# Semaphores for the input-feature loads of a hand-synchronised two-layer graph-attention kernel

A Trainium2 kernel in raw Bass, reviewed for correctness before it was run.

## The reference

~~~python
import numpy as np
import jax
import jax.numpy as jnp
def _softmax(x, axis=-1):
    return jax.nn.softmax(x, axis=axis)
def _gelu(x):
    return jax.nn.gelu(x, approximate=True)
def _silu(x):
    return jax.nn.silu(x)
def _sigmoid(x):
    return jax.nn.sigmoid(x)
def _layernorm(x, axis=-1, eps=1e-5):
    m = jnp.mean(x, axis=axis, keepdims=True)
    v = jnp.var(x, axis=axis, keepdims=True)
    return (x - m) / jnp.sqrt(v + eps)
def _scatter_add(tgt, idx, src, axis=0):
    return tgt.at[idx].add(src)
def _segment_sum(src, seg, n):
    return jax.ops.segment_sum(src, seg, n)
kernel_name = 'mk_adj_resnorm_d2_adj_512_d1fbb5'
def setup_inputs(seed: int = 0):
    np.random.seed(seed)
    _w = jnp.asarray
    def _rec_inputs():
        import jax
        import jax.numpy as jnp
        _gk = jax.random.key(seed)
        x = -0.0005207 + 1.001 * jax.random.normal(jax.random.fold_in(_gk, 1), (16, 1024, 512), jnp.float32)
        _a = jax.random.bernoulli(jax.random.fold_in(_gk, 2), 0.015625, (16, 1024, 1024))
        adj = _a.astype(jnp.int32)
        return x, adj
    x, adj = _rec_inputs()
    def _L0_gnn_setup():
        import jax, jax.numpy as jnp
        import numpy as np
        NEG_INF = -1e+30
        NEG_SLOPE = 0.2
        key = jax.random.key(seed)
        k1, k2, k3, k4, k5 = jax.random.split(key, 5)
        B, N, D, H = (2, 2048, 512, 8)
        k = D // H
        return {'x': jax.random.normal(k1, (B, N, D), dtype=jnp.float32), 'A': jax.random.randint(k2, (B, N, N), 0, 2, dtype=jnp.int32), 'W_proj': jax.random.normal(k3, (D, D), dtype=jnp.float32) * (1.0 / np.sqrt(D)), 'W_att': jax.random.normal(k4, (H, 2 * k), dtype=jnp.float32) * (1.0 / np.sqrt(2 * k)), 'b_att': jax.random.normal(k5, (H,), dtype=jnp.float32) * 0.01}
    _L0_gnn_all = _L0_gnn_setup()
    _L0_gnn_in = {k: v for k, v in _L0_gnn_all.items() if k in ('W_proj', 'W_att', 'b_att', )}
    del _L0_gnn_all
    def _L1_gnn_setup():
        import jax, jax.numpy as jnp
        import numpy as np
        NEG_INF = -9000000000000000.0
        ALPHA = 0.2
        key = jax.random.key(seed)
        k1, k2, k3, k4, k5 = jax.random.split(key, 5)
        B, N, F_in, F_out, H = (4, 2048, 512, 64, 8)
        x = jax.random.normal(k1, (B, N, F_in), dtype=jnp.float32)
        adj = jax.random.randint(k2, (B, N, N), 0, 2, dtype=jnp.int32)
        W = jax.random.normal(k3, (H, F_in, F_out), dtype=jnp.float32) * (1.0 / np.sqrt(F_in))
        a1 = jax.random.normal(k4, (H, F_out), dtype=jnp.float32) * (1.0 / np.sqrt(2 * F_out))
        a2 = jax.random.normal(k5, (H, F_out), dtype=jnp.float32) * (1.0 / np.sqrt(2 * F_out))
        return {'x': x, 'adj': adj, 'W': W, 'a1': a1, 'a2': a2}
    _L1_gnn_all = _L1_gnn_setup()
    _L1_gnn_in = {k: v for k, v in _L1_gnn_all.items() if k in ('W', 'a1', 'a2', )}
    del _L1_gnn_all
    return {
        "x": x,
        "adj": adj,
        "L0_gnn_W_proj": _L0_gnn_in["W_proj"],
        "L0_gnn_W_att": _L0_gnn_in["W_att"],
        "L0_gnn_b_att": _L0_gnn_in["b_att"],
        "L1_gnn_W": _L1_gnn_in["W"],
        "L1_gnn_a1": _L1_gnn_in["a1"],
        "L1_gnn_a2": _L1_gnn_in["a2"],
    }
def reference(x, adj, L0_gnn_W_proj, L0_gnn_W_att, L0_gnn_b_att, L1_gnn_W, L1_gnn_a1, L1_gnn_a2):
    import jax
    import jax.numpy as jnp
    def _L0_gnn_ref(x, A, W_proj, W_att, b_att):
        import jax, jax.numpy as jnp
        import numpy as np
        NEG_INF = -1e+30
        NEG_SLOPE = 0.2
        B, N, _ = x.shape
        H, two_k = W_att.shape
        k = two_k // 2
        xp = jnp.einsum('bnd,do->bno', x, W_proj)
        xh = xp.reshape(B, N, H, k).transpose(0, 2, 1, 3)
        a_src = jnp.einsum('bhnk,hk->bhn', xh, W_att[:, :k])
        a_dst = jnp.einsum('bhnk,hk->bhn', xh, W_att[:, k:])
        scores = a_src[:, :, :, None] + a_dst[:, :, None, :] + b_att[None, :, None, None]
        scores = jax.nn.leaky_relu(scores, negative_slope=NEG_SLOPE)
        mask = (A > 0)[:, None, :, :]
        scores = jnp.where(mask, scores, NEG_INF)
        att = jax.nn.softmax(scores, axis=-1)
        out = jax.nn.relu(jnp.einsum('bhij,bhjk->bhik', att, xh))
        return out.transpose(0, 2, 1, 3).reshape(B, N, H * k)
    def _L1_gnn_ref(x, adj, W, a1, a2):
        import jax, jax.numpy as jnp
        import numpy as np
        NEG_INF = -9000000000000000.0
        ALPHA = 0.2
        h = jnp.einsum('bnf,hfo->bhno', x, W)
        s1 = jnp.einsum('bhno,ho->bhn', h, a1)
        s2 = jnp.einsum('bhno,ho->bhn', h, a2)
        e = jax.nn.leaky_relu(s1[..., :, None] + s2[..., None, :], negative_slope=ALPHA)
        mask = (adj > 0)[:, None, :, :]
        attn = jax.nn.softmax(jnp.where(mask, e, NEG_INF), axis=-1)
        h_prime = jnp.einsum('bhnm,bhmo->bhno', attn, h)
        B, H, N, Fo = h_prime.shape
        return jnp.transpose(h_prime, (0, 2, 1, 3)).reshape(B, N, H * Fo)
    x = _layernorm(x + _L0_gnn_ref(x, adj, L0_gnn_W_proj, L0_gnn_W_att, L0_gnn_b_att), axis=-1)
    x = _layernorm(x + _L1_gnn_ref(x, adj, L1_gnn_W, L1_gnn_a1, L1_gnn_a2), axis=-1)
    return x
_drawn_inputs = setup_inputs
def setup_inputs(seed=0):
    import zlib
    import numpy as np
    out = dict(_drawn_inputs(seed))
    spreads = {}
    factors = {'L0_gnn_b_att': 64.0}
    for name, (base, spread) in spreads.items():
        noise = np.random.default_rng([zlib.crc32(name.encode()), seed]).standard_normal(out[name].shape)
        drawn = base * np.exp(spread * noise) if base else spread * noise
        out[name] = jnp.asarray(drawn.astype(out[name].dtype))
    for name, factor in factors.items():
        out[name] = (out[name] * factor).astype(out[name].dtype)
    return out
~~~

## The kernel before

This version failed with a semaphore race:

~~~text
SemaphoreRace: PE (I-10170) waits for semaphore $103 x_in0 >= 16, which can be met by SP (I-64) (incremented it to 16) and also by SP (I-66) (incremented it to 32): on hardware the wait may pass after either.
~~~

~~~python
import numpy as np
import concourse.bass as bass
from concourse import mybir
from contextlib import ExitStack
fp32 = mybir.dt.float32
bf16 = mybir.dt.bfloat16
fp8 = mybir.dt.float8e4
int32 = mybir.dt.int32
ALU = mybir.AluOpType
ACT = mybir.ActivationFunctionType
AX = mybir.AxisListType
P = 128
B, N, D = 16, 1024, 512
H, K = 8, 64
T = N // P
F = D // P
KD = K + 1
PARTS = 3
W3 = PARTS * KD
UNITS = 2 * B
SLOPE = 0.2
EPS = 1e-5
EDGE = 2.0 ** -6
SIGN_TO_EDGE = 4
CHUNK = 2
NCHUNK = T // CHUNK
HALF = T // 2
assert H * K == D
def gat_two_layers(nc, x, adj, W0, att0, b0, W1, a1, a2, ident_in, select_in, out):
    ctx = ExitStack()
    with ctx:
        def sb(name, shape, dt):
            return ctx.enter_context(nc.sbuf_tensor(name, shape, dt))
        def pb(name, shape, dt):
            return ctx.enter_context(nc.psum_tensor(name, shape, dt))
        def sem(name):
            return ctx.enter_context(nc.semaphore(name))
        ident = sb("ident", [P, P], fp32)
        ident_b = sb("ident_b", [P, P], bf16)
        ones = sb("ones", [P, P], fp32)
        select = sb("select", [P, H, P], bf16)
        weight = [sb(f"weight{l}", [P, F, D], fp32) for l in range(2)]
        score_w = [sb(f"score_w{l}", [P, F, 2 * H], fp32) for l in range(2)]
        score_b = sb("score_b", [P, 2, 2 * H], fp32)
        half_neg = sb("half_neg", [P, HALF], fp32)
        xs = [sb(f"xs{p}", [P, T, D], fp32) for p in range(2)]
        mask = [sb(f"mask{p}", [P, T, N], fp8) for p in range(2)]
        adj_rows = sb("adj_rows", [P, 2, N], bf16)
        xT = sb("xT", [P, 2, F, P], fp32)
        h_ones = [sb(f"h_ones{q}", [P, T, H, KD], fp32) for q in range(2)]
        sd = [sb(f"sd{q}", [P, T, 2 * H], fp32) for q in range(2)]
        sT = [sb(f"sT{q}", [P, N], bf16) for q in range(2)]
        s_parts = sb("s_parts", [P, T, P], bf16)
        s_rest = sb("s_rest", [P, T, H], fp32)
        d_max = sb("d_max", [P, P], fp32)
        d_maxT = sb("d_maxT", [P, 1], fp32)
        d_diag = sb("d_diag", [P, H], fp32)
        d_top = sb("d_top", [P, H], fp32)
        zt = sb("zt", [P, T, H], fp32)
        args = sb("args", [P, 4, T, H], fp32)
        uvpq = [sb(f"uvpq{q}", [P, 4, T, H], fp32) for q in range(2)]
        h_sum = sb("h_sum", [P, D], fp32)
        h_mean = [sb(f"h_mean{q}", [P, H, K], fp32) for q in range(2)]
        neg = [sb(f"neg{k}", [P, T, N], fp8) for k in range(2)]
        pos = [sb(f"pos{k}", [P, T, N], fp8) for k in range(2)]
        y = sb("y", [P, 2, T, KD], fp32)
        y_parts = [sb(f"y_parts{k}", [P, 2, T, PARTS, KD], bf16) for k in range(2)]
        sums = [sb(f"sums{k}", [P, T, 2, KD], fp32) for k in range(2)]
        den = [sb(f"den{k}", [P, 3, T], fp32) for k in range(2)]
        o = sb("o", [P, T, D], fp32)
        stats = sb("stats", [P, T, 6], fp32)
        mv = sb("mv", [P, T, 2], fp32)
        rstd = sb("rstd", [P, T], fp32)
        staged = sb("staged", [P, 2, 2, D], fp32)
        s_ps = [pb(f"s_ps{k}", [P, N], fp32) for k in range(2)]
        acc = [pb(f"acc{k}", [P, 512], fp32) for k in range(2)]
        misc = pb("misc", [P, 512], fp32)
        misc_b = misc[:, :].bitcast(bf16).rearrange("p (t n) -> p t n", t=T)
        wide = pb("wide", [P, 512], fp32)
        const_in = sem("const_in")
        w_in = sem("w_in")
        att_in = sem("att_in")
        x_in = [sem(f"x_in{k}") for k in range(2)]
        adj_in = [sem(f"adj_in{k}") for k in range(2)]
        out_stored = [sem(f"out_stored{k}") for k in range(2)]
        setup_dve = sem("setup_dve")
        setup_pool = sem("setup_pool")
        passed = sem("passed")
        s_rows = sem("s_rows")
        attended = sem("attended")
        xT_ps = sem("xT_ps")
        h_ps = sem("h_ps")
        sd_ps = sem("sd_ps")
        mask_ps = sem("mask_ps")
        guard_ps = sem("guard_ps")
        sT_ps = sem("sT_ps")
        mean_ps = sem("mean_ps")
        signed = sem("signed")
        xT_copied = sem("xT_copied")
        h_copied = sem("h_copied")
        exps = sem("exps")
        mean_copied = sem("mean_copied")
        rounded = sem("rounded")
        acc_read = sem("acc_read")
        neg_made = sem("neg_made")
        edges = sem("edges")
        rest = sem("rest")
        sd_copied = sem("sd_copied")
        mask_copied = sem("mask_copied")
        guard = sem("guard")
        sT_made = sem("sT_made")
        sT_copied = sem("sT_copied")
        dens = sem("dens")
        normed = sem("normed")
        applied = sem("applied")
        scaled = sem("scaled")
        combined = sem("combined")
        summed = sem("summed")
        rstds = sem("rstds")
        GUARD = 6
        def wait(eng, s, value):
            if not isinstance(value, int) or value > 0:
                eng.wait_ge(s, value)
        def stand_apart(eng):
            eng.sem_inc(passed, 1)
        def phases(eng, phase):
            phase(-1, 3)
            phase(0, 0)
            loops = B // 2 - 1
            with eng.Fori(0, loops) as i:
                for phi in (1, 2, 3):
                    phase(i, phi)
                phase(i + 1, 0)
            for phi in (1, 2, 3):
                phase(loops, phi)
            phase(loops + 1, 0)
        def parts_of(pair, phi):
            if not isinstance(pair, int):
                return True, True, True
            u = 4 * pair + phi
            return 0 <= u < UNITS, u + 1 < UNITS, u - 1 >= 0
        def next_phase(pair, phi):
            return (pair, phi + 1) if phi < 3 else (pair + 1, 0)
        def prev_phase(pair, phi):
            return (pair, phi - 1) if phi > 0 else (pair - 1, 3)
        def graph_of(pair, phi):
            return 2 * pair + phi % 2
        def mask_graph(pair, phi):
            return graph_of(*next_phase(pair, phi)) if phi in (0, 3) else None
        mask_jobs = {0: (2, 5), 1: (2, 5), 2: (0,), 3: (0,), 4: (0,), 5: (0,)}
        prep_heads = (2, 3, 4, 5)
        def mask_tile(h, it):
            at = [(a, b) for a in sorted(mask_jobs) for b in mask_jobs[a]]
            return at.index((h, it)) if (h, it) in at else None
        def heads_ahead(pair, phi, h):
            attn, prep, _ = parts_of(pair, phi)
            if h < H - 1:
                return (pair, phi, h + 1) if attn else None
            return (*next_phase(pair, phi), 0) if prep else None
        def head_behind(pair, phi, h):
            attn, _, ends = parts_of(pair, phi)
            if h > 0:
                return (pair, phi, h - 1) if attn else None
            return (*prev_phase(pair, phi), H - 1) if ends else None
        def unit(pair, phi):
            return 4 * pair + phi
        block = ctx.enter_context(nc.Block())
        @block.sync
        def _(sp):
            sp.dma_start(ident[:, :], ident_in).then_inc(const_in, 16)
            sp.dma_start(select[:, :, :].bitcast(mybir.dt.uint16), select_in).then_inc(const_in, 16)
            sp.dma_start(weight[0][:, :, :], W0.rearrange("(k p) o -> p k o", p=P)).then_inc(w_in, 16)
            for k in range(F):
                sp.dma_start(weight[1][:, k, :].rearrange("p (h o) -> p h o", h=H),
                             W1[:, k * P:(k + 1) * P, :].rearrange("h p o -> p h o")).then_inc(w_in, 16)
            for n, v in enumerate((att0[:, 0:K], att0[:, K:2 * K], a1, a2)):
                sp.dma_start(o[:, n, :].rearrange("p (h o) -> p h o", h=H),
                             v.rearrange("(a h) o -> a h o", a=1).to_broadcast([P, H, K])).then_inc(att_in, 16)
            sp.dma_start(score_b[:, 0, 0:H], b0.rearrange("(a h) -> a h", a=1).to_broadcast([P, H]))\
              .then_inc(att_in, 16)
            def load_x(g, p, half):
                tiles = slice(half * HALF, (half + 1) * HALF)
                src = x[bass.ds(g, 1)].rearrange("a (t p) d -> p (a t) d", p=P)
                sp.dma_start(xs[p][:, tiles, :], src[:, tiles, :]).then_inc(x_in[half], 16)
            for half in range(2):
                load_x(0, 0, half)
            def phase(pair, phi):
                attn, prep, ends = parts_of(pair, phi)
                done = T * unit(*prev_phase(pair, phi))
                g = graph_of(*prev_phase(pair, phi))
                final = ends and phi in (0, 3)
                for k in range(T // 2):
                    if final:
                        wait(sp, applied, done + 2 * (k + 1))
                        dst = out[bass.ds(g, 1)].rearrange("a (t p) d -> p (a t) d", p=P)
                        sp.dma_start(dst[:, 2 * k:2 * k + 2, :], staged[:, k % 2, :, :])\
                          .then_inc(out_stored[k % 2], 16)
                    if k % 2 == 1 and prep and attn and phi in (0, 3):
                        load_x(mask_graph(pair, phi), (phi + 1) % 2, k // 2)
            phases(sp, phase)
            for k in range(2):
                sp.wait_ge(out_stored[k], 16 * (2 * B + 1))
        @block.gpsimd
        def _(pool):
            def load_adj(g, it):
                src = adj[bass.ds(g, 1)].rearrange("a (t p) j -> p (a t) j", p=P)
                pool.dma_start(adj_rows[:, it % 2, :], src[:, it, :]).then_inc(adj_in[it % 2], 16)
            nc.gpsimd.memset(half_neg[:, :], -0.5).then_inc(setup_pool, 1)
            nc.gpsimd.memset(h_ones[0][:, :, :, K:KD], 1.0).then_inc(setup_pool, 1)
            nc.gpsimd.memset(h_ones[1][:, :, :, K:KD], 1.0).then_inc(setup_pool, 1)
            pool.wait_ge(setup_pool, 3)
            load_adj(0, 0)
            load_adj(0, 1)
            def scale_head(pair, phi, h):
                u, q = unit(pair, phi), phi % 2
                g = H * u + h
                if h == 0:
                    pool.wait_ge(exps, u + 1)
                    pool.wait_ge(h_copied, T * (u + 1))
                for k in range(2):
                    wait(pool, rest, 4 * g - 1 + k)
                    factor = uvpq[q][:, 2 + k, :, h:h + 1].to_broadcast([P, T, KD])
                    nc.gpsimd.tensor_tensor(y[:, k], h_ones[q][:, :, h, :], factor, ALU.mult).then_inc(scaled, 1)
            def combine_head(pair, phi, h):
                u, q = unit(pair, phi), phi % 2
                g = H * u + h
                s, r = sums[h % 2], den[h % 2]
                pool.wait_ge(acc_read, T * (g + 1))
                for k in range(2):
                    factor = uvpq[q][:, k, :, h:h + 1].to_broadcast([P, T, KD])
                    nc.gpsimd.tensor_tensor(s[:, :, k, :], s[:, :, k, :], factor, ALU.mult).then_inc(combined, 1)
                pool.wait_ge(combined, 6 * g + 2)
                nc.gpsimd.tensor_tensor(s[:, :, 0, :], s[:, :, 0, :], s[:, :, 1, :], ALU.add).then_inc(combined, 1)
                oh, fill = o[:, :, h * K:(h + 1) * K], s[:, :, 1, 0:K]
                pool.wait_ge(dens, 3 * g + 3)
                if h == 0:
                    wait(pool, normed, 24 * u)
                    pool.wait_ge(mean_copied, u + 1)
                nc.gpsimd.tensor_tensor(fill, r[:, 0:1, :].rearrange("p a t -> p t a").to_broadcast([P, T, K]),
                                        h_mean[q][:, h:h + 1, :].to_broadcast([P, T, K]), ALU.mult)\
                  .then_inc(combined, 1)
                nc.gpsimd.tensor_tensor(oh, s[:, :, 0, 0:K],
                                        r[:, 2:3, :].rearrange("p a t -> p t a").to_broadcast([P, T, K]), ALU.mult)\
                  .then_inc(combined, 1)
                pool.wait_ge(combined, 6 * g + 5)
                nc.gpsimd.tensor_tensor(oh, oh, fill, ALU.add).then_inc(combined, 1)
            def rstd_half(pair, phi, half):
                u = unit(pair, phi)
                tiles = slice(half * HALF, (half + 1) * HALF)
                wait(pool, normed, 24 * u + 12 * (half + 1))
                stand_apart(pool)
                nc.gpsimd.tensor_scalar(rstd[:, tiles], mv[:, tiles, 1], EPS, None, ALU.add).then_inc(rstds, 1)
                pool.wait_ge(rstds, 4 * u + 2 * half + 1)
                nc.gpsimd.tensor_tensor(rstd[:, tiles], rstd[:, tiles], half_neg[:, :], ALU.pow).then_inc(rstds, 1)
            def sum_tile(pair, phi, t):
                u, q = unit(pair, phi), phi % 2
                if t == 0:
                    return
                pool.wait_ge(h_copied, T * u + t + 1)
                if t == 1:
                    wait(pool, mean_ps, u)
                else:
                    pool.wait_ge(summed, (T - 1) * u + t - 1)
                first = h_ones[q][:, 0, :, 0:K] if t == 1 else h_sum[:, :].rearrange("p (h o) -> p h o", h=H)
                nc.gpsimd.tensor_tensor(h_sum[:, :].rearrange("p (h o) -> p h o", h=H), first,
                                        h_ones[q][:, t, :, 0:K], ALU.add).then_inc(summed, 1)
            def phase(pair, phi):
                attn, prep, ends = parts_of(pair, phi)
                if phi == 1 and not (isinstance(pair, int) and pair == B // 2 - 1):
                    pool.wait_ge(mask_ps, T * (2 * pair + 2))
                    for it in range(2):
                        load_adj(2 * pair + 2, it)
                for h in range(H):
                    ahead, behind = heads_ahead(pair, phi, h), head_behind(pair, phi, h)
                    if ahead:
                        scale_head(*ahead)
                    if behind:
                        combine_head(*behind)
                    if ends and h in (1, 2):
                        rstd_half(*prev_phase(pair, phi), h - 1)
                    if prep and h in prep_heads:
                        for k in range(2):
                            sum_tile(*next_phase(pair, phi), 2 * (h - prep_heads[0]) + k)
                    if prep and phi in (0, 3):
                        g = mask_graph(pair, phi)
                        for it in mask_jobs.get(h, ()):
                            t = mask_tile(h, it)
                            if t < T - 2 or phi == 3:
                                pool.wait_ge(mask_ps, T * g + t + 1)
                                load_adj(g if t < T - 2 else g + 1, (t + 2) % T)
            phases(pool, phase)
        @block.scalar
        def _(act):
            def sign_tile(pair, phi, h, t):
                u, q = unit(pair, phi), phi % 2
                g = H * u + h
                if t == 0:
                    act.wait_ge(s_rows, g + 1)
                    act.wait_ge(sd_copied, T * (u + 1))
                    wait(act, attended, T * (g - 1))
                    stand_apart(act)
                nc.scalar.activation(neg[h % 2][:, t, :], s_ps[h % 2][:, :], ACT.Sign,
                                     bias=sd[q][:, t, H + h:H + h + 1], saturate=False).then_inc(signed, 1)
            def round_part(pair, phi, h, part, k):
                g = H * unit(pair, phi) + h
                if part == 0:
                    act.wait_ge(scaled, 2 * g + k + 1)
                else:
                    act.wait_ge(rest, 4 * g + k + 1)
                nc.scalar.activation(y_parts[h % 2][:, k, :, part, :], y[:, k], ACT.Copy).then_inc(rounded, 1)
            def copy_xT(pair, phi, t):
                n = T * unit(pair, phi) + t
                act.wait_ge(xT_ps, n + 1)
                wait(act, sd_ps, n - 1)
                nc.scalar.activation(xT[:, t % 2], misc[:, :].rearrange("p (k n) -> p k n", k=F), ACT.Copy)\
                  .then_inc(xT_copied, 1)
            def copy_h(pair, phi, t):
                act.wait_ge(h_ps, T * unit(pair, phi) + t + 1)
                nc.scalar.activation(h_ones[phi % 2][:, t, :, 0:K], wide[:, :].rearrange("p (h o) -> p h o", h=H),
                                     ACT.Copy).then_inc(h_copied, 1)
            def phase(pair, phi):
                _, prep, _ = parts_of(pair, phi)
                nxt = next_phase(pair, phi)
                for h in range(H):
                    ahead = heads_ahead(pair, phi, h)
                    for t in range(T):
                        if h == 6 and t == 6 and prep:
                            act.wait_ge(guard, GUARD * (unit(*nxt) + 1))
                            nc.scalar.activation(uvpq[nxt[1] % 2][:, :, :, :], args[:, :, :, :], ACT.Exp)\
                              .then_inc(exps, 1)
                        if ahead:
                            sign_tile(*ahead, t)
                            if t in (1, 2, 4, 6):
                                round_part(*ahead, *{1: (0, 0), 2: (0, 1), 4: (1, 0), 6: (1, 1)}[t])
                        if prep and h in prep_heads and t in (1, 3, 5, 7):
                            tile = 2 * (h - prep_heads[0]) + t // 4
                            (copy_xT if t in (1, 5) else copy_h)(*nxt, tile)
                    if h == 7 and prep:
                        act.wait_ge(mean_ps, unit(*nxt) + 1)
                        nc.scalar.activation(h_mean[nxt[1] % 2][:, :, :],
                                             wide[:, :].rearrange("p (h o) -> p h o", h=H), ACT.Copy,
                                             scale=1.0 / N).then_inc(mean_copied, 1)
            act.wait_ge(setup_pool, 3)
            phases(act, phase)
        @block.vector
        def _(dve):
            chain = [0]
            def link(ins):
                chain[0] += 1
                ins.then_inc(setup_dve, 1)
                dve.wait_ge(setup_dve, chain[0])
            nc.vector.memset(ones[:, :], 1.0)
            for k in range(2):
                nc.vector.memset(staged[:, k, :, :], 0.0).then_inc(out_stored[k], 16)
            nc.vector.memset(d_max[:, :], 0.0)
            nc.vector.memset(s_parts[:, :, :], 0.0)
            link(nc.vector.memset(score_b[:, 1, :], 0.0))
            link(nc.vector.memset(score_b[:, 0, H:2 * H], 0.0))
            dve.wait_ge(const_in, 32)
            link(nc.vector.tensor_copy(ident_b[:, :], ident[:, :]))
            dve.wait_ge(w_in, 16 * (1 + F))
            dve.wait_ge(att_in, 16 * 5)
            for l in range(2):
                for n in range(2):
                    vec = o[:, 2 * l + n, :].rearrange("p (a c) -> p a c", a=1).to_broadcast([P, F, D])
                    tmp = o[:, 4:4 + F, :]
                    link(nc.vector.tensor_tensor(tmp, weight[l][:, :, :], vec, ALU.mult))
                    link(nc.vector.tensor_reduce(score_w[l][:, :, n * H:(n + 1) * H],
                                                 tmp.rearrange("p k (h o) -> p k h o", h=H), AX.X, ALU.add))
            def read_acc(pair, phi, h, it):
                g = H * unit(pair, phi) + h
                dve.wait_ge(attended, T * g + it + 1)
                if it == 0:
                    wait(dve, combined, 6 * (g - 1))
                nc.vector.tensor_reduce(sums[h % 2][:, it],
                                        acc[it % 2][:, 0:2 * W3].rearrange("p (k s c) -> p k c s", k=2, s=PARTS),
                                        AX.X, ALU.add).then_inc(acc_read, 1)
            def make_edges(pair, phi, h, c):
                g = H * unit(pair, phi) + h
                tiles = slice(c * CHUNK, (c + 1) * CHUNK)
                n32, p32, m32 = (b[:, tiles, :].bitcast(int32) for b in (neg[h % 2], pos[h % 2], mask[phi % 2]))
                dve.wait_ge(signed, T * g + CHUNK * (c + 1))
                nc.vector.scalar_tensor_tensor(n32, n32, SIGN_TO_EDGE, m32, ALU.logical_shift_right,
                                               ALU.bitwise_and).then_inc(neg_made, 1)
                dve.wait_ge(neg_made, NCHUNK * g + c + 1)
                nc.vector.tensor_tensor(p32, n32, m32, ALU.bitwise_xor).then_inc(edges, 1)
            def split_y(pair, phi, h, part, k):
                g = H * unit(pair, phi) + h
                yp = y_parts[h % 2]
                dve.wait_ge(rounded, 4 * g + 2 * part + k + 1)
                dst = y[:, k] if part == 0 else yp[:, k, :, 2, :]
                nc.vector.tensor_tensor(dst, y[:, k], yp[:, k, :, part, :], ALU.subtract).then_inc(rest, 1)
            def denominators(pair, phi, h):
                g = H * unit(pair, phi) + h
                s, r = sums[h % 2], den[h % 2]
                dve.wait_ge(combined, 6 * g + 3)
                nc.vector.tensor_scalar(r[:, 0, :], s[:, :, 0, K], 0.0, None, ALU.is_equal).then_inc(dens, 1)
                dve.wait_ge(dens, 3 * g + 1)
                nc.vector.tensor_tensor(r[:, 1, :], s[:, :, 0, K], r[:, 0, :], ALU.add).then_inc(dens, 1)
                dve.wait_ge(dens, 3 * g + 2)
                nc.vector.reciprocal(r[:, 2, :], r[:, 1, :]).then_inc(dens, 1)
            def norm_tile(pair, phi, t):
                u, p = unit(pair, phi), phi % 2
                n = 24 * u + 3 * t
                if t == 0:
                    dve.wait_ge(combined, 6 * H * (u + 1))
                if phi < 2:
                    nc.vector.scalar_tensor_tensor(xs[p][:, t, :], o[:, t, :], 0.0, xs[p][:, t, :], ALU.max, ALU.add)\
                      .then_inc(normed, 1)
                else:
                    nc.vector.tensor_tensor(xs[p][:, t, :], o[:, t, :], xs[p][:, t, :], ALU.add).then_inc(normed, 1)
                dve.wait_ge(normed, n + 1)
                nc.vector.bn_stats(stats[:, t, :], xs[p][:, t, :]).then_inc(normed, 1)
                dve.wait_ge(normed, n + 2)
                stand_apart(dve)
                nc.vector.bn_aggr(mv[:, t, :], stats[:, t, :]).then_inc(normed, 1)
            def apply_tile(pair, phi, t):
                u, p = unit(pair, phi), phi % 2
                dst = xs[p][:, t, :] if phi < 2 else staged[:, t // 2 % 2, t % 2, :]
                if t % HALF == 0:
                    dve.wait_ge(rstds, 4 * u + 2 * (t // HALF + 1))
                if phi >= 2 and t % 2 == 0:
                    wait(dve, out_stored[t // 2 % 2], 16 * (2 * graph_of(pair, phi) + t // 4 + 1))
                nc.vector.tensor_scalar(dst, xs[p][:, t, :], mv[:, t, 0:1], rstd[:, t:t + 1], ALU.subtract, ALU.mult)\
                  .then_inc(applied, 1)
            def copy_sd(pair, phi, t):
                u = unit(pair, phi)
                dve.wait_ge(sd_ps, T * u + t + 1)
                nc.vector.tensor_tensor(sd[phi % 2][:, t, :], misc[:, 0:2 * H], score_b[:, phi // 2, :], ALU.add)\
                  .then_inc(sd_copied, 1)
            def copy_mask(g, p, it):
                dve.wait_ge(mask_ps, T * g + it + 1)
                stand_apart(dve)
                nc.vector.tensor_scalar(mask[p][:, :, it * P:(it + 1) * P], misc_b, 0.0, EDGE, ALU.is_gt, ALU.mult, saturate=False)\
                  .then_inc(mask_copied, 1)
            def guard_a(pair, phi):
                u, q = unit(pair, phi), phi % 2
                s, d = sd[q][:, :, 0:H], sd[q][:, :, H:2 * H]
                dve.wait_ge(sd_copied, T * (u + 1))
                nc.vector.tensor_reduce(d_max[:, 0:H], d.rearrange("p t h -> p h t"), AX.X, ALU.max)\
                  .then_inc(guard, 1)
                nc.vector.tensor_copy(s_parts[:, :, 0:H], s).then_inc(sT_made, 1)
                dve.wait_ge(sT_made, 4 * u + 1)
                nc.vector.tensor_tensor(s_rest[:, :, :], s, s_parts[:, :, 0:H], ALU.subtract).then_inc(sT_made, 1)
                dve.wait_ge(sT_made, 4 * u + 2)
                nc.vector.tensor_copy(s_parts[:, :, H:2 * H], s_rest[:, :, :]).then_inc(sT_made, 1)
                dve.wait_ge(sT_made, 4 * u + 3)
                nc.vector.tensor_tensor(s_parts[:, :, 2 * H:3 * H], s_rest[:, :, :], s_parts[:, :, H:2 * H],
                                        ALU.subtract).then_inc(sT_made, 1)
            def guard_b(pair, phi):
                u = unit(pair, phi)
                dve.wait_ge(guard_ps, 2 * u + 1)
                nc.vector.tensor_reduce(d_maxT[:, :], misc[:, 0:P], AX.X, ALU.max).then_inc(guard, 1)
                dve.wait_ge(guard, GUARD * u + 2)
                nc.vector.tensor_scalar(d_diag[:, :], ident[:, 0:H], d_maxT[:, 0:1], None, ALU.mult)\
                  .then_inc(guard, 1)
            def guard_c(pair, phi):
                u, q = unit(pair, phi), phi % 2
                s, d = sd[q][:, :, 0:H], sd[q][:, :, H:2 * H]
                dve.wait_ge(guard_ps, 2 * u + 2)
                nc.vector.tensor_copy(d_top[:, :], misc[:, 0:H]).then_inc(guard, 1)
                dve.wait_ge(guard, GUARD * u + 4)
                top = d_top[:, :].rearrange("p (a h) -> p a h", a=1).to_broadcast([P, T, H])
                nc.vector.tensor_tensor(args[:, 2], d, top, ALU.subtract)
                nc.vector.tensor_tensor(zt[:, :, :], s, top, ALU.add).then_inc(guard, 1)
                dve.wait_ge(guard, GUARD * u + 5)
                nc.vector.tensor_scalar(args[:, 0], zt[:, :, :], 1.0 - SLOPE, 0.0, ALU.mult, ALU.min)
                nc.vector.tensor_scalar(args[:, 1], zt[:, :, :], SLOPE - 1.0, 0.0, ALU.mult, ALU.min)
                nc.vector.tensor_scalar(args[:, 3], args[:, 2], SLOPE, None, ALU.mult).then_inc(guard, 1)
            def copy_sT(pair, phi):
                dve.wait_ge(sT_ps, unit(pair, phi) + 1)
                nc.vector.tensor_copy(sT[phi % 2][:, :].rearrange("p (t n) -> p t n", t=T), misc_b)\
                  .then_inc(sT_copied, 1)
            def phase(pair, phi):
                attn, prep, ends = parts_of(pair, phi)
                nxt, prv = next_phase(pair, phi), prev_phase(pair, phi)
                for h in range(H):
                    ahead, behind = heads_ahead(pair, phi, h), head_behind(pair, phi, h)
                    for it in range(T):
                        if attn:
                            read_acc(pair, phi, h, it)
                        if prep and phi in (0, 3) and mask_tile(h, it) is not None:
                            copy_mask(mask_graph(pair, phi), (phi + 1) % 2, mask_tile(h, it))
                        if ahead and it in (2, 3, 5, 7):
                            split_y(*ahead, *{2: (0, 0), 3: (0, 1), 5: (1, 0), 7: (1, 1)}[it])
                        if ahead and it % 2 == 1:
                            make_edges(*ahead, it // 2)
                        if behind and it == 6:
                            denominators(*behind)
                        if ends:
                            if h in (1, 2) and it % 2 == 0:
                                norm_tile(*prv, HALF * (h - 1) + it // 2)
                            if h in (2, 3) and it in (1, 3, 5, 7)[:2]:
                                for k in range(2):
                                    apply_tile(*prv, HALF * (h - 2) + it - 1 + k)
                        if prep and h in prep_heads and it in (3, 7):
                            copy_sd(*nxt, 2 * (h - prep_heads[0]) + it // 4)
                        if prep and h == 6:
                            if it == 0:
                                guard_a(*nxt)
                            if it == 2:
                                guard_b(*nxt)
                            if it == 4:
                                guard_c(*nxt)
                            if it == 6:
                                copy_sT(*nxt)
            phases(dve, phase)
        @block.tensor
        def _(pe):
            def rows_of_s(pair, phi, h):
                u, q = unit(pair, phi), phi % 2
                g = H * u + h
                if h == 0:
                    pe.wait_ge(sT_copied, u + 1)
                wait(pe, signed, T * (g - 1))
                for k in range(2):
                    last = nc.tensor.matmul(s_ps[h % 2][:, k * 512:(k + 1) * 512], select[:, h, :],
                                            sT[q][:, k * 512:(k + 1) * 512], start=True, stop=True)
                last.then_inc(s_rows, 1)
            def attend(pair, phi, h, it):
                g = H * unit(pair, phi) + h
                n = T * g + it
                wait(pe, acc_read, n - 1)
                if it == 0:
                    pe.wait_ge(rest, 4 * g + 4)
                stand_apart(pe)
                cols = slice(it * P, (it + 1) * P)
                for k, edge in enumerate((pos[h % 2], neg[h % 2])):
                    for t in range(T):
                        if it == 0 and k == 0 and t % CHUNK == 0:
                            pe.wait_ge(edges, NCHUNK * g + t // CHUNK + 1)
                            stand_apart(pe)
                        last = nc.tensor.matmul(acc[it % 2][:, k * W3:(k + 1) * W3], edge[:, t, cols],
                                                y_parts[h % 2][:, k, t].rearrange("p s c -> p (s c)"),
                                                start=(t == 0), stop=(t == T - 1))
                last.then_inc(attended, 1)
            def transpose_mask(g, it):
                pe.wait_ge(adj_in[it % 2], 16 * (T // 2 * g + it // 2 + 1))
                for t in range(T):
                    last = nc.tensor.transpose(misc_b[:, t, :], adj_rows[:, it % 2, t * P:(t + 1) * P], ident_b[:, :])
                last.then_inc(mask_ps, 1)
            def transpose_x(pair, phi, t):
                u, p = unit(pair, phi), phi % 2
                if phi < 2:
                    if t % HALF == 0:
                        pe.wait_ge(x_in[t // HALF], 16 * (graph_of(pair, phi) + 1))
                else:
                    pe.wait_ge(applied, T * (u - 2) + t + 1)
                for k in range(F):
                    last = nc.tensor.transpose(misc[:, k * P:(k + 1) * P], xs[p][:, t, k * P:(k + 1) * P], ident[:, :])
                last.then_inc(xT_ps, 1)
            def project(pair, phi, t):
                u, l = unit(pair, phi), phi // 2
                n = T * u + t
                pe.wait_ge(xT_copied, n + 1)
                if t == 0:
                    wait(pe, mean_copied, u)
                else:
                    pe.wait_ge(h_copied, n)
                for k in range(F):
                    last = nc.tensor.matmul(wide[:, :], xT[:, t % 2, k, :], weight[l][:, k, :],
                                            start=(k == 0), stop=(k == F - 1))
                last.then_inc(h_ps, 1)
                for k in range(F):
                    last = nc.tensor.matmul(misc[:, 0:2 * H], xT[:, t % 2, k, :], score_w[l][:, k, :],
                                            start=(k == 0), stop=(k == F - 1))
                last.then_inc(sd_ps, 1)
            def phase(pair, phi):
                attn, prep, ends = parts_of(pair, phi)
                nxt = next_phase(pair, phi)
                u = unit(*nxt)
                empty = (sT_copied, u)
                for h in range(H):
                    ahead = heads_ahead(pair, phi, h)
                    if ahead and attn:
                        rows_of_s(*ahead)
                    for it in range(T):
                        if attn:
                            attend(pair, phi, h, it)
                        if not prep:
                            continue
                        if phi in (0, 3) and mask_tile(h, it) is not None:
                            wait(pe, *empty)
                            g, mt = mask_graph(pair, phi), mask_tile(h, it)
                            transpose_mask(g, mt)
                            empty = (mask_copied, T * g + mt + 1)
                        if h in prep_heads and it in (1, 3, 4, 6):
                            t = 2 * (h - prep_heads[0]) + it // 4
                            if it in (1, 4):
                                wait(pe, *empty)
                                transpose_x(*nxt, t)
                            else:
                                project(*nxt, t)
                                empty = (sd_copied, T * u + t + 1)
                        if h == 6 and it == 1:
                            wait(pe, *empty)
                            pe.wait_ge(guard, GUARD * u + 1)
                            nc.tensor.transpose(misc[:, 0:P], d_max[:, :], ident[:, :]).then_inc(guard_ps, 1)
                        if h == 6 and it == 3:
                            pe.wait_ge(guard, GUARD * u + 3)
                            nc.tensor.matmul(misc[:, 0:H], ones[:, :], d_diag[:, :], start=True, stop=True)\
                              .then_inc(guard_ps, 1)
                        if h == 6 and it == 5:
                            pe.wait_ge(guard, GUARD * u + 4)
                            pe.wait_ge(sT_made, 4 * (u + 1))
                            for t in range(T):
                                last = nc.tensor.transpose(misc_b[:, t, :], s_parts[:, t, :], ident_b[:, :])
                            last.then_inc(sT_ps, 1)
                        if h == 7 and it == 3:
                            pe.wait_ge(summed, (T - 1) * (u + 1))
                            pe.wait_ge(h_copied, T * (u + 1))
                            nc.tensor.matmul(wide[:, :], ones[:, :], h_sum[:, :], start=True, stop=True)\
                              .then_inc(mean_ps, 1)
                    if ahead and not attn:
                        rows_of_s(*ahead)
            pe.wait_ge(setup_dve, 3 + 8)
            phases(pe, phase)
def kernel(x, adj, L0_gnn_W_proj, L0_gnn_W_att, L0_gnn_b_att, L1_gnn_W, L1_gnn_a1, L1_gnn_a2):
    import concourse.bacc as bacc
    from concourse.bass_utils import run_bass_kernel_spmd
    nc = bacc.Bacc("TRN2", target_bir_lowering=False, num_devices=1)
    select = np.zeros((P, H, P), np.uint16)
    for part in range(PARTS):
        for h in range(H):
            select[part * H + h, h, :] = 0x3F80
    ins = {
        "x": np.ascontiguousarray(x), "adj": np.ascontiguousarray(adj), "W0": np.ascontiguousarray(L0_gnn_W_proj),
        "att0": np.ascontiguousarray(L0_gnn_W_att), "b0": np.ascontiguousarray(L0_gnn_b_att),
        "W1": np.ascontiguousarray(L1_gnn_W), "a1": np.ascontiguousarray(L1_gnn_a1),
        "a2": np.ascontiguousarray(L1_gnn_a2), "ident": np.eye(P, dtype=np.float32), "select": select,
    }
    aps = [nc.dram_tensor(f"in_{n}", a.shape, mybir.dt.from_np(a.dtype), kind="ExternalInput").ap()
           for n, a in ins.items()]
    out = nc.dram_tensor("out_x", (B, N, D), fp32, kind="ExternalOutput").ap()
    gat_two_layers(nc, *aps, out)
    r = run_bass_kernel_spmd(nc, [{f"in_{n}": a for n, a in ins.items()}], core_ids=[0])
    return r.results[0]["out_x"]
~~~

## The change

The kernel runs two graph-attention layers, each with a residual and a layernorm, over 16 graphs. Five engines are hand-synchronised as a software pipeline that attends one unit, prepares the next and normalises the previous one. The change gives every x buffer and half its own DMA semaphore, `x_in[p][half]`. PE waits for `16 * (pair + 1)` on it, so each wait refers to the loads of one buffer only.

~~~diff
--- before.py
+++ after.py
@@ -79,9 +79,9 @@
         wide = pb("wide", [P, 512], fp32)
         const_in = sem("const_in")
         w_in = sem("w_in")
         att_in = sem("att_in")
-        x_in = [sem(f"x_in{k}") for k in range(2)]
+        x_in = [[sem(f"x_in{p}{k}") for k in range(2)] for p in range(2)]
         adj_in = [sem(f"adj_in{k}") for k in range(2)]
         out_stored = [sem(f"out_stored{k}") for k in range(2)]
         setup_dve = sem("setup_dve")
         setup_pool = sem("setup_pool")
@@ -180,9 +180,9 @@
               .then_inc(att_in, 16)
             def load_x(g, p, half):
                 tiles = slice(half * HALF, (half + 1) * HALF)
                 src = x[bass.ds(g, 1)].rearrange("a (t p) d -> p (a t) d", p=P)
-                sp.dma_start(xs[p][:, tiles, :], src[:, tiles, :]).then_inc(x_in[half], 16)
+                sp.dma_start(xs[p][:, tiles, :], src[:, tiles, :]).then_inc(x_in[p][half], 16)
             for half in range(2):
                 load_x(0, 0, half)
             def phase(pair, phi):
                 attn, prep, ends = parts_of(pair, phi)
@@ -542,9 +542,9 @@
             def transpose_x(pair, phi, t):
                 u, p = unit(pair, phi), phi % 2
                 if phi < 2:
                     if t % HALF == 0:
-                        pe.wait_ge(x_in[t // HALF], 16 * (graph_of(pair, phi) + 1))
+                        pe.wait_ge(x_in[p][t // HALF], 16 * (pair + 1))
                 else:
                     pe.wait_ge(applied, T * (u - 2) + t + 1)
                 for k in range(F):
                     last = nc.tensor.transpose(misc[:, k * P:(k + 1) * P], xs[p][:, t, k * P:(k + 1) * P], ident[:, :])
~~~

## The check

The check is the build for the chip, then a run in the instruction-level simulator with its race detector on. The run must end, and the outputs must be finite and agree with the reference within bounds. The ways it can end:

A. it passes
B. a data race: two accesses to the same memory (SBUF, PSUM or DRAM) that nothing orders, a PSUM bank conflict among them
C. a semaphore race: a wait that different increments can meet, or an increment or clear that is not ordered with a wait and can change what the wait sees
D. deadlock or hang: instructions wait on each other for ever, whether the build finds the cycle, the simulator stops, or the run times out
E. NaN or inf turns up in an output or on the way
F. wrong values: finite, but they differ from the reference by more than the check allows
G. a read of memory that was never written or still holds another tile's data, or an access out of bounds
H. the build refuses the kernel: no space, an operand or instruction that the hardware rules do not allow, or a check of the builder such as low-precision accumulation
I. the chip stops the program with an error

## The review, before the run

**The changed semaphores.** `x_in[0][half]` gets the initial load and one more in each `phase(i, 3)`. `x_in[1][half]` gets one in each `phase(pair, 0)`. For graph 2·pair+p, the count after its load is 16·(pair+1), which is what PE waits for. The next increment of the same semaphore follows `wait(sp, applied, done + 2 * (k + 1))`, which lies after PE's earlier wait through attention and normalisation. The old race, where graph 1's load could meet graph 0's wait, is closed. The Trainium skill's DMA page asks for one semaphore per in-flight slot, and this now holds.

**Checked and found safe**
- `adj_in`: a row buffer is reloaded only after `mask_ps` of the tile two back.
- `w_in`, `att_in`, `const_in`: each is waited on at its full total. PE inherits them through `setup_dve >= 11` (3 + 8 links).
- PSUM: `s_ps` 4 banks, `acc` 2, `misc` 1, `wide` 1, so 8 in all. `acc` reuse is guarded by `acc_read >= n - 1`, and `misc` by the `empty` pair.
- The two accumulation groups in `acc` run one after the other, so the second `start` loses nothing.
- `y`: `rest >= 4g - 1 + k`. `y_parts`, `neg`, `pos`: `attended >= T(g-1)`.
- `uvpq`, `h_ones`, `sd`, `sT` are doubled, and their reuse is ordered through `scaled`, `combined` and `signed`.
- Edge bits: the sign bit shifted right by 4 lands on 0x08, which is 2^-6 in fp8. The factor cancels in the division, and empty rows take the mean.

**Least trust: normalisation against combination, first in `phase(0, 1)` (u = 1).**
- DVE spreads unit 0's norms over two heads: `if h in (1, 2) and it % 2 == 0: norm_tile(...)`. Tiles 0–3 fall in h = 1 and tiles 4–7 in h = 2. `normed` is therefore 12 after h = 1 and reaches 24 only at (2, 6).
- Pool, in its loop h = 1, runs `combine_head` for local head 0 (g = 8). It makes three `combined` increments, so the count is 48 + 3 = 51. After `dens` it meets `wait(pool, normed, 24 * u)`, that is `normed >= 24`. The wait protects `o`.
- DVE starts h = 2 with `read_acc`. At `it == 0` it meets `wait(dve, combined, 6 * (g - 1))` with g = 10, that is `combined >= 54`. This needs head 8 fully combined, because `sums[0]` is reused.
- Pool stands at 51 waiting for 24 norms. DVE stands at 12 norms waiting for 54. `norm_tile(4)` comes after that `read_acc` in the same iteration, so neither can move.

Nothing else raises either semaphore. `phase(0, 0)` escapes because u = 0 skips the `normed` wait and `ends` is false.

Removing that wait alone would not be enough. Pool's `rstd_half(…, 0)` sits behind `combine_head`, while DVE's `apply_tile` at (2, 1) waits for `rstds`.

A second cycle waits in `phase(0, 3)`. PE at (2, 1) waits for `x_in[0][0] >= 32`. SP issues that load only after `applied >= 20`, which DVE reaches at (2, 3), behind `read_acc(2, 2)`. That read needs PE's `attend(2, 2)`, which follows the blocked transpose.

**Why the earlier report does not contradict this.** The reported PE wait, `x_in0 >= 16`, belongs to the preparation of unit 0. SP's competing load had no wait in front of it. That report therefore came before `phase(0, 1)` and says nothing about the later schedule.

**Before that point.** In `phase(-1, 3)` and `phase(0, 0)` no unordered pair, unwritten read or ambiguous DMA wait was found.

Chances: A 3%, B 3%, C 5%, D 84%, E 1%, F 1%, G 1%, H 1%, I 1%.

Forecast: D

## The result

The version deadlocked.

~~~text
DeadlockException: Deadlock detected!
simulate(): machine quiescent with 16 timeline(s) still parked — deadlock:
  core 0 I-12255: parked on DeviceAcquire { device: Engine { engine: PE, component: WAIT_STAGE }, role: OTHER, parts: DeviceParts { mask: 65535, mode: 0 } }
  core 0 I-12255: parked on SemWait { wait: SyncWait { sync_type: semaphore, id: 140, ant_name: Some("applied"), wait_mode: sem_ge_reg, wait_value: None, wait_reg: Some("PE_tmp_12252") }, receive_overhead_ns: 29 }
  core 0 I-12256: parked on DeviceAcquire { device: Engine { engine: PE, component: WAIT_STAGE }, role: OTHER, parts: DeviceParts { mask: 65535, mode: 0 } }
  core 0 I-12257: parked on DeviceAcquire { device: Engine { engine: PE, component: WAIT_STAGE }, role: OTHER, parts: DeviceParts { mask: 65535, mode: 0 } }
  core 0 I-12258: parked on DeviceAcquire { device: Engine { engine: PE, component: WAIT_STAGE }, role: OTHER, parts: DeviceParts { mask: 65535, mode: 0 } }
  core 0 I-12260: parked on DeviceAcquire { device: Engine { engine: PE, component: WAIT_STAGE }, role: OTHER, parts: DeviceParts { mask: 65535, mode: 0 } }
  core 0 I-22699: parked on SemWait { wait: SyncWait { sync_type: semaphore, id: 140, ant_name: Some("applied"), wait_mode: sem_ge_reg, wait_value: None, wait_reg: Some("SP_tmp_79") }, receive_overhead_ns: 0 }
  core 0 I-2656: parked on SemWait { wait: SyncWait { sync_type: semaphore, id: 141, ant_name: Some("scaled"), wait_mode: sem_ge_reg, wait_value: None, wait_reg: Some("Activation_tmp_2653") }, receive_overhead_ns: 8 }
  core 0 I-2658: parked on DeviceAcquire { device: Engine { engine: Activation, component: WAIT_STAGE }, role: OTHER, parts: DeviceParts { mask: 65535, mode: 0 } }
  core 0 I-479: parked on SemWait { wait: SyncWait { sync_type: semaphore, id: 139, ant_name: Some("normed"), wait_mode: sem_ge_reg, wait_value: None, wait_reg: Some("Pool_tmp_475") }, receive_overhead_ns: 8 }
  core 0 I-5305: parked on SemWait { wait: SyncWait { sync_type: semaphore, id: 142, ant_name: Some("combined"), wait_mode: sem_ge_reg, wait_value: None, wait_reg: Some("DVE_tmp_5302") }, receive_overhead_ns: 7 }
  core 0 I-5306: parked on DeviceAcquire { device: Engine { engine: DVE, component: WAIT_STAGE }, role: OTHER, parts: DeviceParts { mask: 65535, mode: 0 } }
  core 0 I-5308: parked on DeviceAcquire { device: Engine { engine: DVE, component: WAIT_STAGE }, role: OTHER, parts: DeviceParts { mask: 65535, mode: 0 } }
  Core 0: DVE waits for PL, PL waits for DVE.
  The program has branches, so an instruction said to be still to come may never run.
[cut]
~~~

## The repair

A later version passed the same check. Against the failing version:

~~~diff
--- before.py
+++ after.py
@@ -111,6 +111,7 @@
         sT_made = sem("sT_made")
         sT_copied = sem("sT_copied")
         dens = sem("dens")
+        residual = sem("residual")
         normed = sem("normed")
         applied = sem("applied")
         scaled = sem("scaled")
@@ -234,7 +235,7 @@
                 oh, fill = o[:, :, h * K:(h + 1) * K], s[:, :, 1, 0:K]
                 pool.wait_ge(dens, 3 * g + 3)
                 if h == 0:
-                    wait(pool, normed, 24 * u)
+                    wait(pool, residual, T * u)
                     pool.wait_ge(mean_copied, u + 1)
                 nc.gpsimd.tensor_tensor(fill, r[:, 0:1, :].rearrange("p a t -> p t a").to_broadcast([P, T, K]),
                                         h_mean[q][:, h:h + 1, :].to_broadcast([P, T, K]), ALU.mult)\
@@ -247,7 +248,7 @@
             def rstd_half(pair, phi, half):
                 u = unit(pair, phi)
                 tiles = slice(half * HALF, (half + 1) * HALF)
-                wait(pool, normed, 24 * u + 12 * (half + 1))
+                pool.wait_ge(normed, 2 * (T * u + HALF * (half + 1)))
                 stand_apart(pool)
                 nc.gpsimd.tensor_scalar(rstd[:, tiles], mv[:, tiles, 1], EPS, None, ALU.add).then_inc(rstds, 1)
                 pool.wait_ge(rstds, 4 * u + 2 * half + 1)
@@ -399,19 +400,20 @@
                 nc.vector.tensor_tensor(r[:, 1, :], s[:, :, 0, K], r[:, 0, :], ALU.add).then_inc(dens, 1)
                 dve.wait_ge(dens, 3 * g + 2)
                 nc.vector.reciprocal(r[:, 2, :], r[:, 1, :]).then_inc(dens, 1)
-            def norm_tile(pair, phi, t):
+            def add_residual(pair, phi, t):
                 u, p = unit(pair, phi), phi % 2
-                n = 24 * u + 3 * t
                 if t == 0:
                     dve.wait_ge(combined, 6 * H * (u + 1))
                 if phi < 2:
                     nc.vector.scalar_tensor_tensor(xs[p][:, t, :], o[:, t, :], 0.0, xs[p][:, t, :], ALU.max, ALU.add)\
-                      .then_inc(normed, 1)
+                      .then_inc(residual, 1)
                 else:
-                    nc.vector.tensor_tensor(xs[p][:, t, :], o[:, t, :], xs[p][:, t, :], ALU.add).then_inc(normed, 1)
-                dve.wait_ge(normed, n + 1)
-                nc.vector.bn_stats(stats[:, t, :], xs[p][:, t, :]).then_inc(normed, 1)
-                dve.wait_ge(normed, n + 2)
+                    nc.vector.tensor_tensor(xs[p][:, t, :], o[:, t, :], xs[p][:, t, :], ALU.add).then_inc(residual, 1)
+            def norm_tile(pair, phi, t):
+                n = T * unit(pair, phi) + t
+                dve.wait_ge(residual, n + 1)
+                nc.vector.bn_stats(stats[:, t, :], xs[phi % 2][:, t, :]).then_inc(normed, 1)
+                dve.wait_ge(normed, 2 * n + 1)
                 stand_apart(dve)
                 nc.vector.bn_aggr(mv[:, t, :], stats[:, t, :]).then_inc(normed, 1)
             def apply_tile(pair, phi, t):
@@ -488,11 +490,16 @@
                         if behind and it == 6:
                             denominators(*behind)
                         if ends:
-                            if h in (1, 2) and it % 2 == 0:
-                                norm_tile(*prv, HALF * (h - 1) + it // 2)
-                            if h in (2, 3) and it in (1, 3, 5, 7)[:2]:
+                            if h == 1 and it < HALF:
                                 for k in range(2):
-                                    apply_tile(*prv, HALF * (h - 2) + it - 1 + k)
+                                    add_residual(*prv, 2 * it + k)
+                            if h == 1 and it >= HALF:
+                                norm_tile(*prv, it - HALF)
+                            if h == 2 and it < HALF:
+                                norm_tile(*prv, it + HALF)
+                            if h in (2, 3) and it in (0, 1):
+                                for k in range(2):
+                                    apply_tile(*prv, HALF * (h - 2) + 2 * it + k)
                         if prep and h in prep_heads and it in (3, 7):
                             copy_sd(*nxt, 2 * (h - prep_heads[0]) + it // 4)
                         if prep and h == 6:
~~~

## Which parts matter

Each of these was run through the same check:

- only the part of the repair at lines 114 to 114 (from `normed = sem("normed")`) of the failing version: deadlocked, as before
- only the part of the repair at lines 250 to 250 (from `wait(pool, normed, 24 * u + 12 * (half + 1))`) of the failing version: deadlocked, as before
- the repair without its part at lines 237 to 237 (from `wait(pool, normed, 24 * u)`) of the failing version: deadlocked, as before
- the repair without its part at lines 250 to 250 (from `wait(pool, normed, 24 * u + 12 * (half + 1))`) of the failing version: deadlocked, as before
- the repair without its part at lines 491 to 495 (from `if h in (1, 2) and it % 2 == 0:`) of the failing version: deadlocked, as before

## Why

**The fault.** It lies in lines that the x-load change does not touch. Three sets of lines form it:

- In Pool's `combine_head`, for the first head of a unit: `wait(pool, normed, 24 * u)`.
- In DVE's `phase`: `if h in (1, 2) and it % 2 == 0:` with `norm_tile(*prv, HALF * (h - 1) + it // 2)`, at three `normed` increments per tile.
- In DVE's `read_acc`: `wait(dve, combined, 6 * (g - 1))`.

**The order of events, counted in `phase(0, 1)`.** This is the first phase of the loop's first trip. The unit attended is u = 1 and the unit being normalised is 0.

- DVE at h = 1 normalises tiles 0–3, so `normed` = 12. At it = 6 `denominators` passes on `combined >= 51`.
- Pool at h = 1 combines head g = 8. It has raised `combined` from 48 to 51 and then waits for `normed >= 24`. The last three increments of that head come after this wait.
- DVE at h = 2, it = 0 runs `read_acc` with g = 10 and waits for `combined >= 54`. Its `norm_tile(4)` stands after that wait, in the same iteration.

Pool waits for norms behind DVE's wait. DVE waits for increments behind Pool's wait. The message says the same: Pool is parked on `normed`, DVE on `combined`, "DVE waits for PL, PL waits for DVE".

The other engines follow. PE at (2, 1) waits for `applied >= 1`. ACT at h = 2 waits for `scaled >= 23`, which Pool's next `scale_head` would give. SP has run ahead to `phase(0, 3)` and waits for `applied >= 18`. The message prints no wait values, so the trip rests on this count.

**What cures it.** Pool's wait protects `o`, and after setup the residual add is DVE's only read of `o`. `bn_stats` reads `xs`. The repair puts the add in `add_residual`, with its own semaphore, and runs all eight tiles at h = 1, it 0–3. Pool then waits on `residual, T * u`, that is 8. DVE reaches 8 before any wait that needs the rest of head 8. `o` is still protected, so this is a cure and does not merely silence the check.

**What the part runs show.** Declaring the semaphore alone, or changing the `rstd_half` line alone, still deadlocks. Leaving out any one of three parts still deadlocks too. Their messages are not printed, so the reasons here are counted:

- Without line 237, Pool asks for `normed >= 24`, but unit 0 now gives only 16.
- Without line 250, Pool asks for 12 after h = 1 gave 8. DVE at (2, 0) adds a tile, making 10, and then waits for `rstds >= 2`.
- Without lines 491–495, nothing calls `add_residual`, so `norm_tile` waits on `residual` for ever.

Line 250 is therefore bookkeeping for two increments per tile in place of three. It is needed, but it is not the cure. The `x_in` lines stay as they were.

**A second cycle, not run alone.** In `phase(0, 3)` PE at (2, 1) waits for `x_in[0][0] >= 32`. SP's load follows `applied >= 20`, which the failing DVE order reaches at (2, 3), after `read_acc(2, 2)`. That read needs the `attend(2, 2)` that stands behind PE's wait. The repair applies tiles 0–3 at it 0 and 1, which breaks this cycle by count. No run separates that move from the rest, and the failing run never got that far.

## On a chip

Yes, by the code: each engine waits in its own stream for increments that stand behind the other's wait, and nothing else raises `normed` or `combined`, so the kernel would hang. The Trainium skill's "Debugging Trainium Hangs" gives an unsatisfiable set of semaphore waits as a cause of hangs, which end in an execution timeout; no chip run is shown.

## The review in hindsight

The forecast was right, and it named both waits that the tool later named. The deciding step was to put numbers on two engines at the same trip: "Pool stands at 51 waiting for 24 norms. DVE stands at 12 norms waiting for 54." It also explained why the earlier race report said nothing about this phase.

The reason given for one supporting claim is wrong. The review says "Removing that wait alone would not be enough" because `rstd_half` sits behind `combine_head` while `apply_tile` at (2, 1) waits for `rstds`. Without the `normed` wait, head 8 finishes at 54, since `dens` is already 27 after DVE's (1, 6). `rstd_half(…, 0)` needs `normed >= 12`, which h = 1 gives, and `rstds` reaches 2 in time. That is an order, not a cycle. The claim itself still holds for other reasons. Pool could then overwrite `o` before DVE's residual adds of tiles 3–7 (tile 3's add also stands after `denominators` at (1, 6)), and by count the second cycle would remain.

The second cycle, over `x_in[0][0] >= 32`, holds by count, and the repair's new apply order breaks it. The failing run stopped before it, so no run shows it.

## What to carry to other kernels

When one engine's work is spread over several iterations of a software pipeline, write down the semaphore counts of both engines at each iteration. Look for a wait whose last increments stand behind the waiter's own later increments. A reuse wait must cover every earlier access to the buffer it protects, on every engine, that nothing else orders; check whether it also counts later steps that share the semaphore but do not touch that buffer. When increments per step change, change every wait on that semaphore: the repair with one old threshold left in still deadlocked.
